# A change to a kernel

A Trainium2 kernel in raw Bass. Each change is traced through the code before it is run; then its result is given, and at the end why.

## The inputs

From the reference program:

~~~python
kernel_name = 'mk_adaln_ffn_d1_seqx_r4_7bb747'
~~~

The reference program's inputs, by name, type and shape:

~~~text
x: float32 [32, 64, 1024]
itok_B_8_3872: int32 [32]
L0_cond_log_dt: float32 [64]
L0_cond_C: float32 [64, 64, 2]
L0_cond_log_A_real: float32 [64, 64]
L0_cond_A_imag: float32 [64, 64]
L0_cond_D: float32 [64]
L0_ffn_gate_w: float32 [16, 1024]
L0_ffn_u: float32 [1792, 1024]
L0_ffn_g: float32 [1792, 1024]
L0_ffn_d: float32 [1024, 1792]
~~~

## The kernel

This version passes the check below. Parts that the changes do not touch are left out, as marked.

~~~python
import math
from contextlib import ExitStack
import concourse.bass as bass
from concourse import mybir
B, H, L = 32, 64, 1024
N = 64
P = 128
E, INTER, K = 16, 112, 2
TOK = B * H
C = L // P
HG = P // B
G = H // HG
LO = 32
SEG = 3 * LO
KROW = L + P
MT = -(-K * TOK // P) + E - 1
LOG2E = 1.0 / math.log(2.0)
LN2_HI = 0.693359375
LN2_LO = math.log(2.0) - LN2_HI
TWO_PI = 2.0 * math.pi
TWO_PI_HI = 6.28125
TWO_PI_MID = round((TWO_PI - TWO_PI_HI) * 2**20) / 2**20
TWO_PI_LO = TWO_PI - TWO_PI_HI - TWO_PI_MID
ROUND = 1.5 * 2.0**23
PI_IN = 3.1415925
EXP_TERMS = 7
GU = 2 * INTER
LEAST = K * TOK // P
MC = MT + 1
WB = 4
PIECES = ((0, 4), (4, 8), (8, 16), (16, 24), (24, K * G))
NONE = 4 * K * TOK
HALF_DOWN = (P - 1) / (2.0 * P)
def build(nc, x_time, x_rows, lengths, params, skip, gate_t, gu_t, d_t, out):
    fp32, i32, u32 = mybir.dt.float32, mybir.dt.int32, mybir.dt.uint32
    ALU, ACT, AX = mybir.AluOpType, mybir.ActivationFunctionType, mybir.AxisListType
    ctx = ExitStack()
    with ctx:
        def sb(name, shape, dt=fp32):
            return ctx.enter_context(nc.sbuf_tensor(name, shape, dt))
        def pb(name, shape, dt=fp32):
            return ctx.enter_context(nc.psum_tensor(name, shape, dt))
        def sem(name):
            return ctx.enter_context(nc.semaphore(name))
        k_rows = nc.dram_tensor("k_rows", [H, KROW], fp32)
        y_rows = nc.dram_tensor("y_rows", [TOK, L], fp32).ap()
        flat = sb("arena", [P, 2 * HG * L + H * 2 * LO + 2 * HG * C * B + 2 * C * P])
        toep = flat[:, 0:2 * HG * L].rearrange("p (s h l) -> p s h l", s=2, h=HG)
        at = 2 * HG * L
        mag = flat[:, at:at + H * 2 * LO].rearrange("p (h l) -> p h l", h=H)
        at += H * 2 * LO
        u_t = flat[:, at:at + 2 * HG * C * B].rearrange("p (s h n) -> p s h n", s=2, h=HG)
        at += 2 * HG * C * B
        y_t = flat[:, at:at + 2 * C * P].rearrange("p (s c n) -> p s c n", s=2, c=C)
        slot_row = flat[:, 0:K * G * P].rearrange("p (j r) -> p j r", j=K * G)
        slot_hot = flat[:, K * G * (P + 2 * MC):K * G * (P + 3 * MC)].rearrange("p (j n) -> p j n", j=K * G)
        slot_tile = flat[:, K * G * P:K * G * (P + 2 * MC)].rearrange("p (j n) -> p j n", j=K * G)
        par = sb("par", [P, 5, H])
        LOGDT, LOGA, AIM, CRE, CIM = range(5)
# ... lines 60 to 66 left out
        steps = sb("steps", [P, SEG])
        off_turns = sb("off_turns", [P, SEG])
        off_rad = sb("off_rad", [P, SEG])
        phase = sb("phase", [P, 2, HG, SEG])
        turns = sb("turns", [P, 2, HG, SEG])
        angle = sb("angle", [P, 2, HG, SEG])
        wave = sb("wave", [P, 2, HG, SEG])
        am = sb("am", [P, 2, HG, LO])
        am2 = sb("am2", [P, 2, HG, LO])
        bm = sb("bm", [P, 2, HG, LO])
        k_sb = sb("k_sb", [LO, 2, HG, LO])
        zero = sb("zero", [H, P])
        y_tok = sb("y_tok", [P, 2, L])
        mask_t = sb("mask_t", [P, C, B])
        len_i = sb("len_i", [P, B], i32)
        len_f = sb("len_f", [P, B])
        time_col = sb("time_col", [P, C])
        ident = sb("ident", [P, P])
        gate_sb = sb("gate_sb", [P, C, E])
        logits = sb("logits", [P, G, E])
        top_v = sb("top_v", [P, G, 8])
        top_i = sb("top_i", [P, G, 8], u32)
        iota_row = sb("iota_row", [P, P])
        not_before = sb("not_before", [P, P])
        ones = sb("ones", [P, P])
        token_no = sb("token_no", [P, K * G])
        spread = sb("spread", [P, G, E])
        total = sb("total", [P, G])
        top2 = sb("top2", [P, K, G])
        weight = sb("weight", [P, K, G])
        norm = sb("norm", [P, G])
        expert = sb("expert", [P, K, G])
        chosen = sb("chosen", [P, K, G, E])
        both = sb("both", [P, E, G])
# ... lines 101 to 117 left out
        tile_i = sb("tile_i", [P, 2, MC], i32)
        ends_i = sb("ends_i", [P, E], i32)
        w_gu = sb("w_gu", [P, WB * C * GU])
        w_d = sb("w_d", [INTER, WB * L])
        ys = sb("ys", [P, 2, L])
        ys_t = sb("ys_t", [P, 2, C, P])
        weight_now = sb("weight_now", [P, 2])
        silu = sb("silu", [P, 2, INTER])
        hid = sb("hid", [P, 2, INTER])
        hid_t = sb("hid_t", [INTER, 2, P])
        od = sb("od", [P, 2, L])
        conv_ps = pb("conv_ps", [P, HG, 512])
        k_ps = pb("k_ps", [LO, HG, LO])
        later_ps = conv_ps[:, 0, 0:E * G].rearrange("p (e g) -> p e g", e=E)
        count_ps = conv_ps[:, 1, 0:E * G].rearrange("p (e g) -> p e g", e=E)
        table_ps = conv_ps[:, 2, 0:2 * MC]
        down_ps = conv_ps[:, 0:2, :]
        gu_ps = conv_ps[:, 2, 0:GU]
        hid_ps = conv_ps[0:INTER, 3, 0:P]
        log_ps = pb("log_ps", [P, P])
        ytr_ps = pb("ytr_ps", [P, L])
        par_in = sem("par_in")
        len_in = sem("len_in")
        gate_in = sem("gate_in")
        ys_cleared = sem("ys_cleared")
        x_copied = sem("x_copied")
        spare_out = sem("spare_out")
        zero_made = sem("zero_made")
        pads_out = sem("pads_out")
        chain = sem("chain")
        act_chain = sem("act_chain")
        pool_chain = sem("pool_chain")
        half_sin = sem("half_sin")
# ... lines 151 to 154 left out
        coef_made = sem("coef_made")
        consts_made = sem("consts_made")
        mask_ready = sem("mask_ready")
        growth_made = sem("growth_made")
# ... lines 159 to 162 left out
        wave_made = sem("wave_made")
        am_steps = sem("am_steps")
        factors_made = sem("factors_made")
        k_made = sem("k_made")
        k_copied = sem("k_copied")
        k_added = sem("k_added")
        k_stored = [sem(f"k_stored{i}") for i in range(2)]
        toep_in = [sem(f"toep_in{i}") for i in range(2)]
        toep_first = [[sem(f"toep_first{p}_{h}") for h in range(HG)] for p in range(2)]
        u_in = [sem(f"u_in{i}") for i in range(2)]
        conv_done = sem("conv_done")
        conv_read = sem("conv_read")
        log_done = sem("log_done")
        post_done = sem("post_done")
        ytr_read = sem("ytr_read")
        log_read = sem("log_read")
        top_made = sem("top_made")
        y_stored = [sem(f"y_stored{i}") for i in range(2)]
        starts_marked = sem("starts_marked")
        top_found = sem("top_found")
        spread_made = sem("spread_made")
        spread_exp = sem("spread_exp")
        chosen_made = sem("chosen_made")
        counted = sem("counted")
        hot_made = sem("hot_made")
        hot_row_made = sem("hot_row_made")
        hot_weight_made = sem("hot_weight_made")
        hot_token_made = sem("hot_token_made")
# ... lines 191 to 208 left out
        w_in = [sem(f"w_in{i}") for i in range(WB)]
        gathered = [sem(f"gathered{i}") for i in range(2)]
        scattered = [sem(f"scattered{i}") for i in range(2)]
        block = ctx.enter_context(nc.Block())
        def tiles_in_use(eng):
            return eng.value_load(ends_i[0:1, E - 1:E], min_val=LEAST, max_val=MT)
        def pairs(eng, used, pair):
            with eng.Fori(1, (LEAST - 1) // 2 + 1) as i:
                pair(i)
            with eng.Fori((LEAST - 1) // 2 + 1, (MT - 3) // 2) as i:
                with eng.If(used >= 2 * i + 1):
                    pair(i)
        def first_step(s):
            return min(s - (s + 1) % 2, MT - 2)
        def hs(g):
            return bass.ds(g * HG, HG)
        @block.sync
        def _(sp):
            sp.dma_start(par[:, :, :], params).then_inc(par_in, 16)
            sp.dma_start(skip_row[:, :], skip).then_inc(par_in, 16)
            sp.dma_start(len_i[:, :], lengths.partition_broadcast(P)).then_inc(len_in, 16)
            sp.dma_start(gate_sb[:, :, :], gate_t).then_inc(gate_in, 16)
            def copy_x(q):
                part = slice(q * (TOK // 4), (q + 1) * (TOK // 4))
                sp.dma_start(out[part, :], x_rows[part, :]).then_inc(x_copied, 16)
            sp.wait_ge(ys_cleared, 1)
            sp.dma_start(out[TOK:, :], ys[:, 0, :]).then_inc(spare_out, 16)
            sp.wait_ge(zero_made, 1)
            sp.dma_start(k_rows.ap()[:, 0:P - 1], zero[:, 0:P - 1]).then_inc(pads_out, 16)
            for q in range(3):
                copy_x(q)
            sp.wait_ge(pads_out, 16)
            def load_expert(e):
                s = e % WB
                sp.dma_start(w_gu[:, s * C * GU:(s + 1) * C * GU], gu_t[e]).then_inc(w_in[s], 16)
                sp.dma_start(w_d[:, s * L:(s + 1) * L], d_t[e]).then_inc(w_in[s], 16)
            for g in range(G):
                p, i = g % 2, g // 2
                sp.wait_ge(k_added, g + 1)
                sp.dma_start(bass.AP(k_rows, g * HG * KROW + P - 1, [[LO, LO], [KROW, HG], [1, LO]]),
                             k_sb[:, p, :, :]).then_inc(k_stored[p], 16)
                if g >= 2:
                    sp.wait_ge(conv_done, (g - 1) * HG)
                sp.dma_start(u_t[:, p, :, :], x_time[:, g * HG:(g + 1) * HG, :]).then_inc(u_in[p], 16)
                sp.wait_ge(k_stored[p], 16 * (i + 1))
                if g < 2:
                    for h in range(HG):
                        sp.dma_start(toep[:, p, h, :], bass.AP(k_rows, (g * HG + h) * KROW, [[1, P], [1, L]])
                                     ).then_inc(toep_first[p][h], 16)
                else:
                    sp.dma_start(toep[:, p, :, :], bass.AP(k_rows, g * HG * KROW, [[1, P], [KROW, HG], [1, L]])
                                 ).then_inc(toep_in[p], 16)
            for e in range(WB):
                load_expert(e)
            copy_x(3)
            for e in range(WB):
                sp.wait_ge(w_in[e % WB], 32)
                sp.sem_inc(weights_ready, 1)
            sp.wait_ge(ends_made, 1)
            sp.wait_ge(lists_made, 1)
            for e in range(WB, E):
                end = sp.value_load(ends_i[0:1, e - WB:e - WB + 1], min_val=1, max_val=MT)
                sp.wait_ge(down_done, end)
                load_expert(e)
                sp.wait_ge(w_in[e % WB], 32 * (e // WB + 1))
                sp.sem_inc(weights_ready, 1)
        @block.gpsimd
        def _(pool):
            made = [0]
            def link(ins):
                made[0] += 1
                ins.then_inc(pool_chain, 1)
                pool.wait_ge(pool_chain, made[0])
            nc.gpsimd.memset(zero[:, :], 0.0).then_inc(zero_made, 1)
            for k, m in ((0, LO), (1, LO), (2, 1)):
                nc.gpsimd.iota(steps[:, k * LO:(k + 1) * LO], [[m, LO]], base=0, channel_multiplier=0,
                               allow_small_or_imprecise_dtypes=True)
            nc.gpsimd.iota(time_col[:, :], [[P, C]], base=0, channel_multiplier=1,
                           allow_small_or_imprecise_dtypes=True)
            nc.gpsimd.iota(iota_row[:, :], [[1, P]], base=0, channel_multiplier=0,
                           allow_small_or_imprecise_dtypes=True)
            nc.gpsimd.iota(token_no[:, :], [[0, K], [P, G]], base=1, channel_multiplier=1,
                           allow_small_or_imprecise_dtypes=True)
            nc.gpsimd.iota(spare[:, :], [[0, 1]], base=TOK + 1, channel_multiplier=1,
                           allow_small_or_imprecise_dtypes=True)
            nc.gpsimd.memset(ys[:, :, :], 0.0).then_inc(ys_cleared, 1)
            nc.gpsimd.memset(ones[:, :], 1.0)
            link(nc.gpsimd.memset(not_before[:, :], 0.0))
            nc.gpsimd.affine_select(out=not_before[:, :], in_=not_before[:, :], compare_op=ALU.is_gt, fill=-1.0,
                                    base=0, pattern=[[1, P]], channel_multiplier=-1)
            link(nc.gpsimd.memset(ident[:, :], 0.0))
            nc.gpsimd.affine_select(out=ident[:, :], in_=ident[:, :], compare_op=ALU.not_equal, fill=1.0,
                                    base=0, pattern=[[-1, P]], channel_multiplier=1).then_inc(consts_made, 1)
            pool.wait_ge(consts_made, 1)
            pool.wait_ge(decay_made, 1)
            def growth(lo, hi):
                nc.gpsimd.tensor_tensor(mag[:, lo:hi, :], decay[:, lo:hi].unsqueeze(2).to_broadcast([P, hi - lo, 2 * LO]),
                                        steps[:, LO:].unsqueeze(1).to_broadcast([P, hi - lo, 2 * LO]),
                                        ALU.mult).then_inc(growth_made, 1)
            growth(0, 2 * HG)
            def phases(g, p, first):
                if not first:
                    pool.wait_ge(angle_made, g - 1)
                nc.gpsimd.tensor_tensor(phase[:, p, :, :],
                                        omega[:, hs(g)].unsqueeze(2).to_broadcast([P, HG, SEG]),
                                        steps[:, :].unsqueeze(1).to_broadcast([P, HG, SEG]),
                                        ALU.mult).then_inc(phase_made, 1)
            def factors(g, p, first):
                pool.wait_ge(wave_made, g + 1)
                if not first:
                    pool.wait_ge(k_made, g - 1)
                bc = [P, HG, LO]
                nc.gpsimd.tensor_tensor(am[:, p, :, :], wave[:, p, :, 0:LO],
                                        cs_re[:, hs(g)].unsqueeze(2).to_broadcast(bc), ALU.mult).then_inc(am_steps, 1)
                nc.gpsimd.tensor_tensor(am2[:, p, :, :], wave[:, p, :, LO:2 * LO],
                                        cs_im[:, hs(g)].unsqueeze(2).to_broadcast(bc), ALU.mult).then_inc(am_steps, 1)
                nc.gpsimd.tensor_tensor(bm[:, p, :, :], wave[:, p, :, 2 * LO:], mag[:, hs(g), LO:],
                                        ALU.mult).then_inc(am_steps, 1)
                pool.wait_ge(am_steps, 4 * g + 3)
                nc.gpsimd.tensor_tensor(am[:, p, :, :], am[:, p, :, :], am2[:, p, :, :], ALU.add).then_inc(am_steps, 1)
                pool.wait_ge(am_steps, 4 * g + 4)
                nc.gpsimd.tensor_tensor(am[:, p, :, :], am[:, p, :, :], mag[:, hs(g), 0:LO],
                                        ALU.mult).then_inc(factors_made, 1)
            pool.wait_ge(omega_made, 1)
# ... lines 333 to 335 left out
            link(nc.gpsimd.tensor_tensor(tmp[:, 23, :], par[:, AIM, :], par[:, AIM, :], ALU.mult))
            nc.gpsimd.tensor_tensor(tmp[:, 22, :], tmp[:, 22, :], tmp[:, 23, :], ALU.add).then_inc(square_made, 1)
            growth(2 * HG, H)
            link(nc.gpsimd.memset(not_first[:, :, :], 1.0))
            nc.gpsimd.memset(not_first[:, :, 0:1], 0.0).then_inc(starts_marked, 1)
            pool.wait_ge(coef_made, 1)
            pool.wait_ge(mag_made, 1)
# ... lines 343 to 362 left out
            def gather(t):
                if t >= 2:
                    pool.wait_ge(turned, t - 1)
                nc.gpsimd.indirect_dma_start(
                    out=ys[:, t % 2, :], out_offset=None, in_=y_rows,
                    in_offset=bass.IndirectOffsetOnAxis(ap=from_row[:, t:t + 1], axis=0),
                    bounds_check=TOK - 1, oob_is_err=False).then_inc(gathered[t % 2], 16)
            def scatter(t):
                pool.wait_ge(od_act, t + 1)
                pool.wait_ge(od_dve, t + 1)
                if t >= 1:
                    pool.wait_ge(scattered[(t - 1) % 2], 16 * ((t - 1) // 2 + 1))
                nc.gpsimd.indirect_dma_start(
                    out=out, out_offset=bass.IndirectOffsetOnAxis(ap=to_row[:, t:t + 1], axis=0),
                    in_=od[:, t % 2, :], in_offset=None, compute_op=ALU.add,
                    bounds_check=TOK + P - 1, oob_is_err=True).then_inc(scattered[t % 2], 16)
            pool.wait_ge(sources_made, 1)
            for p in range(2):
                pool.wait_ge(y_stored[p], 16 * (G // 2))
            gather(0)
            gather(1)
# ... lines 384 to 407 left out
        def _(act):
            act.wait_ge(growth_made, 1)
            nc.scalar.activation(mag[:, 0:2 * HG, :], mag[:, 0:2 * HG, :], ACT.Exp).then_inc(mag_made, 1)
            act.wait_ge(trig_in, 1)
            nc.scalar.activation(tmp[:, 10, :], tmp[:, 9, :], ACT.Sin, scale=0.5)
            nc.scalar.activation(tmp[:, 11, :], tmp[:, 9, :], ACT.Sin).then_inc(half_sin, 1)
            def waves(g, p, first):
                act.wait_ge(angle_made, g + 1)
                if not first:
                    act.wait_ge(factors_made, g - 1)
                nc.scalar.activation(wave[:, p, :, :], angle[:, p, :, :], ACT.Sin).then_inc(wave_made, 1)
            def rows_out(g, p, i, first):
                act.wait_ge(post_done, g + 1)
                if not first:
                    act.wait_ge(y_stored[p], 16 * i)
                nc.scalar.copy(y_tok[:, p, :], ytr_ps[:, :]).then_inc(ytr_read, 1)
                act.wait_ge(ytr_read, g + 1)
                act.dma_start(y_rows[bass.ds(g * P, P), :], y_tok[:, p, :]).then_inc(y_stored[p], 16)
            for g in range(2):
                waves(g, g % 2, True)
            act.wait_ge(growth_made, 2)
            nc.scalar.activation(mag[:, 2 * HG:, :], mag[:, 2 * HG:, :], ACT.Exp).then_inc(mag_made, 1)
            for g in range(2, 5):
                waves(g, g % 2, False)
            for p in range(2):
                rows_out(p, p, 0, True)
                waves(5 + p, 1 - p, False)
            with act.Fori(1, (G - 6) // 2) as i:
                for p in range(2):
                    rows_out(2 * i + p, p, i, False)
                    waves(2 * i + 5 + p, 1 - p, False)
            for g in range(G - 6, G):
                rows_out(g, g % 2, g // 2, False)
                if g + 5 < G:
                    waves(g + 5, (g + 5) % 2, False)
            act.wait_ge(spread_made, 2)
            nc.scalar.activation(spread[:, :, :], spread[:, :, :], ACT.Exp)
            nc.scalar.activation(top2[:, :, :], top2[:, :, :], ACT.Exp).then_inc(spread_exp, 1)
            nc.scalar.activation(silu[:, 0, 0:1], len_f[:, 0:1], ACT.Silu)
            def turn_half(t, p, first):
                act.wait_ge(turned, t + 1)
                if not first:
                    act.wait_ge(gu_done, t - 1)
                nc.scalar.copy(ys_t[:, p, 0:C // 2, :], ytr_ps[:, 0:L // 2].rearrange("p (c n) -> p c n", n=P)
                               ).then_inc(yst_act, 1)
            def gate(t, p, first):
                act.wait_ge(gu_done, t + 1)
                if not first:
                    act.wait_ge(hid_made, t - 1)
                nc.scalar.activation(silu[:, p, :], gu_ps[:, 0:INTER], ACT.Silu).then_inc(silu_made, 1)
            def weigh_half(t, p, i, first):
                act.wait_ge(down_done, t + 1)
                act.wait_ge(weight_copied, t + 1)
                if not first:
                    act.wait_ge(scattered[p], 16 * i)
                nc.scalar.mul(od[:, p, 0:L // 2], down_ps[:, 0, :], weight_now[:, p:p + 1]).then_inc(od_act, 1)
            turn_half(0, 0, True)
# ... lines 465 to 472 left out
            def pair(i):
                for p in (1, 0):
                    gate(2 * i + 2 - p, p, False)
                    turn_half(2 * i + 3 - p, 1 - p, False)
                    weigh_half(2 * i + 1 - p, 1 - p, i, False)
            act.wait_ge(ends_made, 1)
            used = tiles_in_use(act)
            pairs(act, used, pair)
# ... lines 481 to 488 left out
        def _(dve):
            made = [0]
            def link(ins):
                made[0] += 1
                ins.then_inc(chain, 1)
                dve.wait_ge(chain, made[0])
            def tt(out, a, b, op):
                link(nc.vector.tensor_tensor(out, a, b, op))
            def ts(out, a, s1, s2, op0, op1):
                link(nc.vector.tensor_scalar(out, a, s1, s2, op0, op1))
            def stt(out, a, s, b, op0, op1):
                link(nc.vector.scalar_tensor_tensor(out, a, s, b, op0, op1))
            def t(i, n=1):
                return tmp[:, i, :] if n == 1 else tmp[:, i:i + n, :]
# ... lines 503 to 530 left out
            def angles(g, p, first):
                dve.wait_ge(phase_made, g + 1)
                off_t = off_turns[:, :].unsqueeze(1).to_broadcast([P, HG, SEG])
                off_r = off_rad[:, :].unsqueeze(1).to_broadcast([P, HG, SEG])
                ph, tu, an = phase[:, p, :, :], turns[:, p, :, :], angle[:, p, :, :]
                nc.vector.scalar_tensor_tensor(tu, ph, 1.0 / TWO_PI, off_t, ALU.mult, ALU.add).then_inc(angle_steps, 1)
                dve.wait_ge(angle_steps, 6 * g + 1)
                nc.vector.tensor_scalar(tu, tu, ROUND, ROUND, ALU.add, ALU.subtract).then_inc(angle_steps, 1)
                dve.wait_ge(angle_steps, 6 * g + 2)
                if not first:
                    dve.wait_ge(wave_made, g - 1)
                nc.vector.scalar_tensor_tensor(an, tu, -TWO_PI_HI, ph, ALU.mult, ALU.add).then_inc(angle_steps, 1)
                dve.wait_ge(angle_steps, 6 * g + 3)
                nc.vector.scalar_tensor_tensor(an, tu, -TWO_PI_MID, an, ALU.mult, ALU.add).then_inc(angle_steps, 1)
                dve.wait_ge(angle_steps, 6 * g + 4)
                nc.vector.scalar_tensor_tensor(an, tu, -TWO_PI_LO, an, ALU.mult, ALU.add).then_inc(angle_steps, 1)
                dve.wait_ge(angle_steps, 6 * g + 5)
                nc.vector.tensor_tensor(an, an, off_r, ALU.add).then_inc(angle_steps, 1)
                dve.wait_ge(angle_steps, 6 * g + 6)
                nc.vector.tensor_scalar(an, an, PI_IN, -PI_IN, ALU.min, ALU.max).then_inc(angle_made, 1)
# ... lines 551 to 580 left out
            def kernel_rows(g, p, i, first):
                dve.wait_ge(k_made, g + 1)
                if not first:
                    dve.wait_ge(k_stored[p], 16 * i)
                nc.vector.tensor_copy(k_sb[:, p, :, :], k_ps[:, :, :]).then_inc(k_copied, 1)
                dve.wait_ge(k_copied, g + 1)
                nc.vector.tensor_tensor(k_sb[0:1, p, :, 0], k_sb[0:1, p, :, 0], skip_row[0:1, hs(g)],
                                        ALU.add).then_inc(k_added, 1)
            def outputs(g, p, first):
                if not first:
                    dve.wait_ge(post_done, g - 1)
                for h in range(HG):
                    dve.wait_ge(conv_done, g * HG + h + 1)
                    nc.vector.tensor_tensor(y_t[:, p, :, h * B:(h + 1) * B],
                                            conv_ps[:, h, 0:C * B].rearrange("p (c b) -> p c b", c=C),
                                            mask_t[:, :, :], ALU.mult).then_inc(conv_read, 1)
            def router(g):
                dve.wait_ge(log_done, g + 1)
                nc.vector.tensor_copy(logits[:, bass.ds(g, 1), :], log_ps[:, 0:E].unsqueeze(1)).then_inc(log_read, 1)
            def choose(lo, hi):
                for g in range(lo, hi):
                    nc.vector.max(top_v[:, g, :], logits[:, g, :]).then_inc(top_found, 1)
                dve.wait_ge(top_found, hi)
                for g in range(lo, hi):
                    nc.vector.max_index(top_i[:, g, :], top_v[:, g, :], logits[:, g, :]).then_inc(top_made, 1)
                dve.wait_ge(top_made, hi)
                n = hi - lo
                link(nc.vector.tensor_copy(expert[:, :, lo:hi], top_i[:, lo:hi, 0:K].rearrange("p g k -> p k g")))
                for k in range(K):
                    tt(chosen[:, k, lo:hi, :], expert[:, k, lo:hi].unsqueeze(2).to_broadcast([P, n, E]),
                       iota_row[:, 0:E].unsqueeze(1).to_broadcast([P, n, E]), ALU.is_equal)
                nc.vector.tensor_tensor(both[:, :, lo:hi].rearrange("p e g -> p g e"), chosen[:, 0, lo:hi, :],
                                        chosen[:, 1, lo:hi, :], ALU.add).then_inc(chosen_made, 1)
                tt(spread[:, lo:hi, :], logits[:, lo:hi, :], top_v[:, lo:hi, 0:1].to_broadcast([P, n, E]), ALU.subtract)
                nc.vector.tensor_tensor(top2[:, :, lo:hi], top_v[:, lo:hi, 0:K].rearrange("p g k -> p k g"),
                                        top_v[:, lo:hi, 0].unsqueeze(1).to_broadcast([P, K, n]),
                                        ALU.subtract).then_inc(spread_made, 1)
            dve.wait_ge(len_in, 16)
            dve.wait_ge(consts_made, 1)
            link(nc.vector.tensor_copy(len_f[:, :], len_i[:, :]))
            for c in range(C):
                last = nc.vector.tensor_scalar(mask_t[:, c, :], len_f[:, :], time_col[:, c:c + 1], None,
                                               ALU.is_gt, ALU.bypass)
            last.then_inc(mask_ready, 1)
            kernel_rows(0, 0, 0, True)
            angles(1, 1, True)
            angles(2, 0, False)
            kernel_rows(1, 1, 0, True)
            angles(3, 1, False)
            dve.wait_ge(mask_ready, 1)
            kernel_rows(2, 0, 1, False)
            outputs(0, 0, True)
            angles(4, 0, False)
            kernel_rows(3, 1, 1, False)
            outputs(1, 1, True)
            router(0)
            angles(5, 1, False)
            with dve.Fori(1, (G - 4) // 2) as i:
                for p in range(2):
                    kernel_rows(2 * i + 2 + p, p, i + 1, False)
                    outputs(2 * i + p, p, False)
                    router(2 * i + p - 1)
                    angles(2 * i + 4 + p, p, False)
            for g in range(G - 4, G):
                if g + 2 < G:
                    kernel_rows(g + 2, g % 2, (g + 2) // 2, False)
                if g == G - 1:
                    dve.wait_ge(log_read, G - 2)
                    choose(0, G - 2)
                outputs(g, g % 2, False)
                router(g - 1)
            router(G - 1)
            dve.wait_ge(log_read, G)
            choose(G - 2, G)
            dve.wait_ge(starts_marked, 1)
            dve.wait_ge(counted, 1)
            link(nc.vector.tensor_tensor_scan(run[:, :, :].rearrange("p e g -> p (e g)"),
                                              not_first[:, :, :].rearrange("p e g -> p (e g)"),
                                              conv_ps[:, 1, 0:E * G], 0.0, ALU.mult, ALU.add))
            ts(tiles[:, :], run[:, :, G - 1], 1.0 / P, HALF_DOWN, ALU.mult, ALU.add)
            ts(tiles[:, :], tiles[:, :], ROUND, ROUND, ALU.add, ALU.subtract)
            ts(tiles[:, :], tiles[:, :], 1.0, None, ALU.max, ALU.bypass)
            link(nc.vector.tensor_tensor_scan(ends[:, :], ones[:, 0:E], tiles[:, :], 0.0, ALU.mult, ALU.add))
            nc.vector.tensor_copy(ends_i[:, :], ends[:, :]).then_inc(ends_made, 1)
            tt(starts[:, :], ends[:, :], tiles[:, :], ALU.subtract)
            dve.wait_ge(spread_exp, 1)
            link(nc.vector.reduce_sum(total[:, :], spread[:, :, :], AX.X))
            link(nc.vector.reciprocal(total[:, :], total[:, :]))
            tt(weight[:, :, :], top2[:, :, :], total[:, :].unsqueeze(1).to_broadcast([P, K, G]), ALU.mult)
            tt(norm[:, :], weight[:, 0, :], weight[:, 1, :], ALU.add)
            link(nc.vector.reciprocal(norm[:, :], norm[:, :]))
            tt(weight[:, :, :], weight[:, :, :], norm[:, :].unsqueeze(1).to_broadcast([P, K, G]), ALU.mult)
            tt(dest[:, :, :], run[:, :, :], later_ps, ALU.add)
            link(nc.vector.scalar_tensor_tensor(dest[:, :, :], starts[:, :].unsqueeze(2).to_broadcast([P, E, G]),
                                                float(P), dest[:, :, :], ALU.mult, ALU.add))
            for k in range(K):
                tt(chosen[:, k, :, :], chosen[:, k, :, :], dest[:, :, :].rearrange("p e g -> p g e"), ALU.mult)
            link(nc.vector.reduce_sum(slot[:, :], chosen[:, :, :, :].rearrange("p k g e -> p (k g) e"), AX.X))
            ts(slot_q[:, :], slot[:, :], 1.0 / P, -HALF_DOWN, ALU.mult, ALU.add)
            ts(slot_q[:, :], slot_q[:, :], ROUND, ROUND, ALU.add, ALU.subtract)
# ... lines 681 to 708 left out
            def turn_rest(t, p, first):
                dve.wait_ge(turned, t + 1)
                if not first:
                    dve.wait_ge(gu_done, t - 1)
                nc.vector.tensor_copy(ys_t[:, p, C // 2:, :], ytr_ps[:, L // 2:].rearrange("p (c n) -> p c n", n=P)
                                      ).then_inc(yst_dve, 1)
            def hidden(t, p, first):
                dve.wait_ge(silu_made, t + 1)
                if not first:
                    dve.wait_ge(hid_turned, t - 1)
                nc.vector.tensor_tensor(hid[:, p, :], silu[:, p, :], gu_ps[:, INTER:], ALU.mult).then_inc(hid_made, 1)
            def hidden_turned(t, p, first):
                dve.wait_ge(hid_turned, t + 1)
                if not first:
                    dve.wait_ge(down_done, t - 1)
                nc.vector.tensor_copy(hid_t[:, p, :], hid_ps).then_inc(hid_read, 1)
            def weight_of(t, p, first):
                if not first:
                    dve.wait_ge(od_act, t - 1)
                    dve.wait_ge(od_dve, t - 1)
                nc.vector.tensor_copy(weight_now[:, p:p + 1], slot_weight[:, bass.ds(t, 1)]).then_inc(weight_copied, 1)
            def weigh_rest(t, p, i, first):
                dve.wait_ge(down_done, t + 1)
                dve.wait_ge(weight_copied, t + 1)
                if not first:
                    dve.wait_ge(scattered[p], 16 * i)
                nc.vector.tensor_scalar(od[:, p, L // 2:], down_ps[:, 1, :], weight_now[:, p:p + 1], None,
                                        ALU.mult, ALU.bypass).then_inc(od_dve, 1)
# ... lines 737 to 751 left out
            def pair(i):
                for p in (1, 0):
                    weight_of(2 * i + 2 - p, p, False)
                    hidden(2 * i + 2 - p, p, False)
                    turn_rest(2 * i + 3 - p, 1 - p, False)
                    weigh_rest(2 * i + 1 - p, 1 - p, i, False)
                    hidden_turned(2 * i + 2 - p, p, False)
            used = tiles_in_use(dve)
            pairs(dve, used, pair)
            with dve.If(used >= MT - 2):
# ... lines 762 to 768 left out
                weigh_rest(MT - 1, (MT - 1) % 2, (MT - 1) // 2, False)
        @block.tensor
        def _(pe):
            def products(g, p, first):
                pe.wait_ge(factors_made, g + 1)
                if not first:
                    pe.wait_ge(k_copied, g)
                for h in range(HG):
                    last = nc.tensor.matmul(k_ps[:, h, :], am[:, p, h, :], bm[:, p, h, :], start=True, stop=True)
                last.then_inc(k_made, 1)
            def convolve_channel(g, h, p, first):
                if not first:
                    pe.wait_ge(conv_read, g * HG + h - HG + 1)
                for d in range(C):
                    last = nc.tensor.matmul(conv_ps[:, h, d * B:C * B], toep[:, p, h, d * P:(d + 1) * P],
                                            u_t[:, p, h, 0:(C - d) * B], start=(d == 0), stop=(d == C - 1))
                last.then_inc(conv_done, 1)
            def convolve_first(g, between):
                pe.wait_ge(u_in[g], 16)
                for h in range(HG):
                    pe.wait_ge(toep_first[g][h], 16)
                    convolve_channel(g, h, g, g == 0)
                    if h == 0:
                        between()
            def convolve(g, p, i):
                pe.wait_ge(u_in[p], 16 * (i + 1))
                pe.wait_ge(toep_in[p], 16 * i)
                for h in range(HG):
                    convolve_channel(g, h, p, False)
            def stay_awake(n):
                for _ in range(n):
                    nc.tensor.matmul(log_ps[:, :], ones[:, :], ones[:, :], start=True, stop=True)
            def post(g, p, first):
                pe.wait_ge(conv_read, g * HG + HG)
                if not first:
                    pe.wait_ge(log_read, g)
                for c in range(C):
                    last = nc.tensor.matmul(log_ps[:, 0:E], y_t[:, p, c, :], gate_sb[:, c, :],
                                            start=(c == 0), stop=(c == C - 1))
                last.then_inc(log_done, 1)
                if not first:
                    pe.wait_ge(ytr_read, g)
                for c in range(C):
                    last = nc.tensor.transpose(ytr_ps[:, c * P:(c + 1) * P], y_t[:, p, c, :], ident[:, :])
                last.then_inc(post_done, 1)
            pe.wait_ge(gate_in, 16)
            pe.wait_ge(consts_made, 1)
            pe.wait_ge(coef_made, 1)
            stay_awake(4)
            products(0, 0, True)
            stay_awake(21)
            convolve_first(0, lambda: products(1, 1, False))
            for g in range(2, 4):
                products(g, g % 2, False)
            convolve_first(1, lambda: None)
            post(0, 0, True)
            products(4, 0, False)
            with pe.Fori(1, (G - 4) // 2) as i:
                for p in range(2):
                    convolve(2 * i + p, p, i)
                    post(2 * i + p - 1, 1 - p, False)
                    products(2 * i + 3 + p, 1 - p, False)
            for g in range(G - 4, G):
                convolve(g, g % 2, g // 2)
                post(g - 1, (g - 1) % 2, False)
                if g + 3 < G:
                    products(g + 3, (g + 3) % 2, False)
            post(G - 1, (G - 1) % 2, False)
            pe.wait_ge(log_read, G)
            stay_awake(8)
            pe.wait_ge(chosen_made, 2)
            nc.tensor.matmul(later_ps, not_before[:, :], both[:, :, :], start=True, stop=True)
            nc.tensor.matmul(count_ps, ones[:, :], both[:, :, :], start=True, stop=True).then_inc(counted, 1)
            pe.wait_ge(ends_made, 1)
            stay_awake(16)
            for q, (lo, hi) in enumerate(PIECES):
                pe.wait_ge(hot_row_made, q + 1)
                pe.wait_ge(hot_weight_made, q + 1)
                pe.wait_ge(hot_token_made, q + 1)
                for j in range(lo, hi):
                    last = nc.tensor.matmul(table_ps, slot_row[:, j, :], slot_tile[:, j, :],
                                            start=(j == 0), stop=(j == K * G - 1))
            last.then_inc(table_made, 1)
            stay_awake(20)
            def gate_up(t, p):
                buf = pe.value_load(tile_i[0:1, 0, bass.ds(t, 1)], min_val=0, max_val=WB - 1)
                need = pe.value_load(tile_i[0:1, 1, bass.ds(t, 1)], min_val=1, max_val=E)
                pe.wait_ge(weights_ready, need)
                pe.wait_ge(yst_act, t + 1)
                pe.wait_ge(yst_dve, t + 1)
                for c in range(C):
                    last = nc.tensor.matmul(gu_ps, ys_t[:, p, c, :], w_gu[:, bass.ds(buf * (C * GU) + c * GU, GU)],
                                            start=(c == 0), stop=(c == C - 1))
                last.then_inc(gu_done, 1)
            def turn(t, p, i):
                pe.wait_ge(gathered[p], 16 * (i + 1))
                for c in range(C):
                    last = nc.tensor.transpose(ytr_ps[:, c * P:(c + 1) * P], ys[:, p, c * P:(c + 1) * P], ident[:, :])
                last.then_inc(turned, 1)
            def down(t, p, first):
                buf = pe.value_load(tile_i[0:1, 0, bass.ds(t, 1)], min_val=0, max_val=WB - 1)
                pe.wait_ge(hid_read, t + 1)
                if not first:
                    pe.wait_ge(od_act, t)
                    pe.wait_ge(od_dve, t)
                for n in range(2):
                    last = nc.tensor.matmul(down_ps[:, n, :], hid_t[:, p, :],
                                            w_d[:, bass.ds(buf * L + n * (L // 2), L // 2)], start=True, stop=True)
                last.then_inc(down_done, 1)
            def turn_hidden(t, p):
                pe.wait_ge(hid_made, t + 1)
                nc.tensor.transpose(hid_ps, hid[:, p, :], ident[:, :]).then_inc(hid_turned, 1)
            turn(0, 0, 0)
            pe.wait_ge(experts_made, 1)
# ... lines 883 to 893 left out
            def pair(i):
                for p in (1, 0):
                    gate_up(2 * i + 2 - p, p)
                    turn(2 * i + 3 - p, 1 - p, i + 1)
                    down(2 * i + 1 - p, 1 - p, False)
                    turn_hidden(2 * i + 2 - p, p)
# ... lines 900 to 909 left out
def kernel(x, itok_B_8_3872, L0_cond_log_dt, L0_cond_C, L0_cond_log_A_real, L0_cond_A_imag, L0_cond_D,
# ... lines 911 to 917 left out
    arrays = {
# ... lines 919 to 921 left out
        "params": np.tile(np.stack([np.broadcast_to(np.asarray(L0_cond_log_dt), (N, H)),
# ... lines 923 to 931 left out
    ins = [nc.dram_tensor(name, a.shape, mybir.dt.from_np(a.dtype), kind="ExternalInput").ap()
           for name, a in arrays.items()]
    out = nc.dram_tensor("out", (TOK + P, L), mybir.dt.float32, kind="ExternalOutput").ap()
# ... lines 935 to 938 left out
~~~

## The check

Each version is built for the chip and then run in the instruction-level simulator with its race detector on. The run must end, and the outputs must be finite and agree with the reference within bounds. A version can fail by a data race, a semaphore race, a deadlock, NaN or inf, wrong values, a read of memory that it has not written, or a refusal by the build. The simulator fills memory that was never written with NaN and refuses most reads of bytes that still belong to an earlier tile.

## Change 1, to the kernel above

~~~diff
--- before.py
+++ after.py
@@ -25,6 +25,8 @@
 PI_IN = 3.1415925
 EXP_TERMS = 7
 GU = 2 * INTER
+IG = P + E
+IGS = 512 // IG
 LEAST = K * TOK // P
 MC = MT + 1
 WB = 4
@@ -82,7 +84,8 @@
         len_f = sb("len_f", [P, B])
         time_col = sb("time_col", [P, C])
         ident = sb("ident", [P, P])
-        gate_sb = sb("gate_sb", [P, C, E])
+        ident_gate = sb("ident_gate", [P, C, IG])
+        log_parts = sb("log_parts", [P, C, E])
         logits = sb("logits", [P, G, E])
         top_v = sb("top_v", [P, G, 8])
         top_i = sb("top_i", [P, G, 8], u32)
@@ -127,15 +130,16 @@
         hid_t = sb("hid_t", [INTER, 2, P])
         od = sb("od", [P, 2, L])
         conv_ps = pb("conv_ps", [P, HG, 512])
-        k_ps = pb("k_ps", [LO, HG, LO])
+        k_bank = pb("k_bank", [P, HG, LO])
+        k_ps = k_bank[0:LO, :, :]
         later_ps = conv_ps[:, 0, 0:E * G].rearrange("p (e g) -> p e g", e=E)
         count_ps = conv_ps[:, 1, 0:E * G].rearrange("p (e g) -> p e g", e=E)
         table_ps = conv_ps[:, 2, 0:2 * MC]
         down_ps = conv_ps[:, 0:2, :]
         gu_ps = conv_ps[:, 2, 0:GU]
         hid_ps = conv_ps[0:INTER, 3, 0:P]
-        log_ps = pb("log_ps", [P, P])
-        ytr_ps = pb("ytr_ps", [P, L])
+        turn_ps = pb("turn_ps", [P, -(-C // IGS), 512])
+        ytr_ps = turn_ps[:, 0:2, :].rearrange("p b n -> p (b n)")
         par_in = sem("par_in")
         len_in = sem("len_in")
         gate_in = sem("gate_in")
@@ -172,7 +176,7 @@
         u_in = [sem(f"u_in{i}") for i in range(2)]
         conv_done = sem("conv_done")
         conv_read = sem("conv_read")
-        log_done = sem("log_done")
+        log_made = sem("log_made")
         post_done = sem("post_done")
         ytr_read = sem("ytr_read")
         log_read = sem("log_read")
@@ -218,6 +222,11 @@
             with eng.Fori((LEAST - 1) // 2 + 1, (MT - 3) // 2) as i:
                 with eng.If(used >= 2 * i + 1):
                     pair(i)
+        def turned_parts():
+            full = C // IGS
+            for b, n, c in ((0, full, IGS), (full, 1, C - full * IGS)):
+                both_of = turn_ps[:, b:b + n, 0:c * IG].rearrange("p b (c n) -> p b c n", n=IG)
+                yield b * IGS, n * c, both_of[:, :, :, 0:P], both_of[:, :, :, P:]
         def first_step(s):
             return min(s - (s + 1) % 2, MT - 2)
         def hs(g):
@@ -227,7 +236,7 @@
             sp.dma_start(par[:, :, :], params).then_inc(par_in, 16)
             sp.dma_start(skip_row[:, :], skip).then_inc(par_in, 16)
             sp.dma_start(len_i[:, :], lengths.partition_broadcast(P)).then_inc(len_in, 16)
-            sp.dma_start(gate_sb[:, :, :], gate_t).then_inc(gate_in, 16)
+            sp.dma_start(ident_gate[:, :, P:], gate_t).then_inc(gate_in, 16)
             def copy_x(q):
                 part = slice(q * (TOK // 4), (q + 1) * (TOK // 4))
                 sp.dma_start(out[part, :], x_rows[part, :]).then_inc(x_copied, 16)
@@ -297,8 +306,10 @@
             nc.gpsimd.affine_select(out=not_before[:, :], in_=not_before[:, :], compare_op=ALU.is_gt, fill=-1.0,
                                     base=0, pattern=[[1, P]], channel_multiplier=-1)
             link(nc.gpsimd.memset(ident[:, :], 0.0))
-            nc.gpsimd.affine_select(out=ident[:, :], in_=ident[:, :], compare_op=ALU.not_equal, fill=1.0,
-                                    base=0, pattern=[[-1, P]], channel_multiplier=1).then_inc(consts_made, 1)
+            link(nc.gpsimd.affine_select(out=ident[:, :], in_=ident[:, :], compare_op=ALU.not_equal, fill=1.0,
+                                         base=0, pattern=[[-1, P]], channel_multiplier=1))
+            nc.gpsimd.tensor_copy(ident_gate[:, :, 0:P], ident[:, :].unsqueeze(1).to_broadcast([P, C, P])
+                                  ).then_inc(consts_made, 1)
             pool.wait_ge(consts_made, 1)
             pool.wait_ge(decay_made, 1)
             def growth(lo, hi):
@@ -420,8 +431,9 @@
                 act.wait_ge(post_done, g + 1)
                 if not first:
                     act.wait_ge(y_stored[p], 16 * i)
-                nc.scalar.copy(y_tok[:, p, :], ytr_ps[:, :]).then_inc(ytr_read, 1)
-                act.wait_ge(ytr_read, g + 1)
+                for c, n, y, _ in turned_parts():
+                    nc.scalar.copy(y_tok[:, p, c * P:(c + n) * P], y).then_inc(ytr_read, 1)
+                act.wait_ge(ytr_read, 2 * g + 2)
                 act.dma_start(y_rows[bass.ds(g * P, P), :], y_tok[:, p, :]).then_inc(y_stored[p], 16)
             for g in range(2):
                 waves(g, g % 2, True)
@@ -595,8 +607,12 @@
                                             conv_ps[:, h, 0:C * B].rearrange("p (c b) -> p c b", c=C),
                                             mask_t[:, :, :], ALU.mult).then_inc(conv_read, 1)
             def router(g):
-                dve.wait_ge(log_done, g + 1)
-                nc.vector.tensor_copy(logits[:, bass.ds(g, 1), :], log_ps[:, 0:E].unsqueeze(1)).then_inc(log_read, 1)
+                dve.wait_ge(post_done, g + 1)
+                for c, n, _, part in turned_parts():
+                    nc.vector.tensor_copy(log_parts[:, c:c + n, :], part).then_inc(log_read, 1)
+                dve.wait_ge(log_read, 2 * g + 2)
+                nc.vector.reduce_sum(logits[:, bass.ds(g, 1), :], log_parts[:, :, :].rearrange("p c e -> p e c"),
+                                     AX.X).then_inc(log_made, 1)
             def choose(lo, hi):
                 for g in range(lo, hi):
                     nc.vector.max(top_v[:, g, :], logits[:, g, :]).then_inc(top_found, 1)
@@ -645,12 +661,12 @@
                 if g + 2 < G:
                     kernel_rows(g + 2, g % 2, (g + 2) // 2, False)
                 if g == G - 1:
-                    dve.wait_ge(log_read, G - 2)
+                    dve.wait_ge(log_made, G - 2)
                     choose(0, G - 2)
                 outputs(g, g % 2, False)
                 router(g - 1)
             router(G - 1)
-            dve.wait_ge(log_read, G)
+            dve.wait_ge(log_made, G)
             choose(G - 2, G)
             dve.wait_ge(starts_marked, 1)
             dve.wait_ge(counted, 1)
@@ -795,28 +811,24 @@
                 pe.wait_ge(toep_in[p], 16 * i)
                 for h in range(HG):
                     convolve_channel(g, h, p, False)
-            def stay_awake(n):
+            def stay_awake(n, bank):
                 for _ in range(n):
-                    nc.tensor.matmul(log_ps[:, :], ones[:, :], ones[:, :], start=True, stop=True)
+                    nc.tensor.matmul(bank, ones[:, :], ones[:, :], start=True, stop=True)
             def post(g, p, first):
                 pe.wait_ge(conv_read, g * HG + HG)
                 if not first:
-                    pe.wait_ge(log_read, g)
+                    pe.wait_ge(log_read, 2 * g)
+                    pe.wait_ge(ytr_read, 2 * g)
                 for c in range(C):
-                    last = nc.tensor.matmul(log_ps[:, 0:E], y_t[:, p, c, :], gate_sb[:, c, :],
-                                            start=(c == 0), stop=(c == C - 1))
-                last.then_inc(log_done, 1)
-                if not first:
-                    pe.wait_ge(ytr_read, g)
-                for c in range(C):
-                    last = nc.tensor.transpose(ytr_ps[:, c * P:(c + 1) * P], y_t[:, p, c, :], ident[:, :])
+                    last = nc.tensor.matmul(turn_ps[:, c // IGS, c % IGS * IG:(c % IGS + 1) * IG], y_t[:, p, c, :],
+                                            ident_gate[:, c, :], start=True, stop=True)
                 last.then_inc(post_done, 1)
             pe.wait_ge(gate_in, 16)
             pe.wait_ge(consts_made, 1)
             pe.wait_ge(coef_made, 1)
-            stay_awake(4)
+            stay_awake(4, turn_ps[:, 2, 0:P])
             products(0, 0, True)
-            stay_awake(21)
+            stay_awake(21, turn_ps[:, 2, 0:P])
             convolve_first(0, lambda: products(1, 1, False))
             for g in range(2, 4):
                 products(g, g % 2, False)
@@ -834,13 +846,13 @@
                 if g + 3 < G:
                     products(g + 3, (g + 3) % 2, False)
             post(G - 1, (G - 1) % 2, False)
-            pe.wait_ge(log_read, G)
-            stay_awake(8)
+            pe.wait_ge(log_read, 2 * G)
+            stay_awake(8, k_bank[:, :, :])
             pe.wait_ge(chosen_made, 2)
             nc.tensor.matmul(later_ps, not_before[:, :], both[:, :, :], start=True, stop=True)
             nc.tensor.matmul(count_ps, ones[:, :], both[:, :, :], start=True, stop=True).then_inc(counted, 1)
             pe.wait_ge(ends_made, 1)
-            stay_awake(16)
+            stay_awake(16, k_bank[:, :, :])
             for q, (lo, hi) in enumerate(PIECES):
                 pe.wait_ge(hot_row_made, q + 1)
                 pe.wait_ge(hot_weight_made, q + 1)
@@ -849,7 +861,7 @@
                     last = nc.tensor.matmul(table_ps, slot_row[:, j, :], slot_tile[:, j, :],
                                             start=(j == 0), stop=(j == K * G - 1))
             last.then_inc(table_made, 1)
-            stay_awake(20)
+            stay_awake(20, k_bank[:, :, :])
             def gate_up(t, p):
                 buf = pe.value_load(tile_i[0:1, 0, bass.ds(t, 1)], min_val=0, max_val=WB - 1)
                 need = pe.value_load(tile_i[0:1, 1, bass.ds(t, 1)], min_val=1, max_val=E)
~~~

### Trace

1. Hunks in order.
- Constants: IG = 128+16 = 144, IGS = 512//144 = 3.
- SBUF: `gate_sb` becomes `ident_gate` [128, 8, 144], and `log_parts` [128, 8, 16] is new.
- PSUM: `k_ps` becomes partitions 0:32 of `k_bank` [128, 4, 32]. `log_ps` and the old `ytr_ps` become `turn_ps` [128, 3, 512], with `ytr_ps` a flat view of its banks 0 and 1.
- Semaphore `log_done` goes and `log_made` comes.
- Helper `turned_parts` yields views of `turn_ps`.
- SP: the gate load goes to columns 128:144 of `ident_gate`.
- Pool: the `ident` select is linked, then copied into columns 0:128, and the copy raises `consts_made`.
- ACT `rows_out`: two copies per group, so `ytr_read` counts 2 per group.
- DVE `router`: two copies (`log_read` +2) and a `reduce_sum` (`log_made` +1). The `choose` waits move to `log_made`.
- PE `post`: eight matmuls of 144 columns replace eight accumulating matmuls and eight transposes. `stay_awake` takes a bank.

2. PSUM space. `conv_ps` takes 4 banks, `k_bank` 512 bytes (one bank if padded) and `turn_ps` 3 banks, which is 8. The old sum with padding was 4+1+1+2 = 8. A matmul output of 144 fp32 is 576 bytes. Per bank three of them take 432 columns, so c = 2 ends at 432, c = 5 ends at 432 of bank 1, and c = 7 ends at 288 of bank 2. None crosses a bank. The space closes.

3. SBUF growth: `gate_sb` was 512 bytes per partition, `ident_gate` is 4608 and `log_parts` 512. About 4.5 KiB is added. The whole total cannot be formed, since declarations are left out.

4. Is `ident_gate` complete before PE reads it? The DMA writes columns 128: under `gate_in`, and PE waits `gate_in` 16. Pool now does `link(affine_select)`, so the following `tensor_copy` reads a finished `ident` even across Q7 cores. `consts_made` rises on that copy and PE waits for it. The two writers touch disjoint columns. Closed.

5. Values of `post`. The output is `y_t.T @ [I | gate_c]`: 128 columns of transposed y and 16 of partial logits. Each matmul has `start=True, stop=True`. The Trainium skill's PSUM page says a `first_mm` clears the bits of the whole bank, not data, so c = 1 leaves the data of c = 0 intact and nothing accumulates across it. The sum over c is formed by `reduce_sum` over "p e c". This is the same dot product in another order.

6. The views. For (0, 2, 3), `turn_ps[:, 0:2, 0:432]` becomes [128, 2, 3, 144], giving y [128, 2, 3, 128] and part [128, 2, 3, 16], with c = 0, n = 6. For (2, 1, 2) it gives [128, 1, 2, ...], with c = 6, n = 2. Order b, c matches c = 0..7. Destinations are `y_tok[:, p, 0:768]` and `log_parts[:, 0:6, :]`: 768 and 96 elements, equal counts but different ranks. Could the build refuse this? `stay_awake` likewise writes `k_bank[:, :, :]` [128, 4, 32] from a 128-column operand, and `reduce_sum` writes [128, 1, 16]. The Trainium skill does not say whether the builder compares shapes; no printed line decides it. It stays a lesser risk. Three free dims per operand are few, and only ACT, DVE and PE touch PSUM.

7. `post` against its readers. `post(g)` waits `log_read` and `ytr_read` at 2*g. For g = 1 that is 2 and 2: both copies of group 0 by DVE and ACT. For g = 8, 16; for g = 15, 30. Each semaphore has one incrementing engine in order. DVE itself waits `log_read` 2*g+2 before the reduction. The next group's copies into `log_parts` are issued after that `reduce_sum` on the same queue, without a wait on `log_made`. That is a write after a read on DVE; the Vector page's warning concerns a read after a write, and that case has a wait.

8. Does merging the log and transpose phases make a cycle? DVE `router(g-1)` follows `outputs(g)` and now needs `post(g-1)`, thus `ytr_read` from `rows_out(g-2)`. ACT reaches that after `waves(g+2)`, needing `angles(g+2)`. In the loop DVE has already issued `angles(g+3)` before `router(g-1)`. For g = 1, `router(0)` needs only `post(0)`, which has no read waits. For the last, `post(15)` waits `log_read` 30, raised by `router(14)`, issued before `router(15)`. No cycle.

9. `choose(0, 14)` waits `log_made` 14. Before it, `router(13)` was issued at g = 14, so 14 is reachable. `choose(14, 16)` waits 16. Both order the logits reads.

10. `stay_awake` banks. The first 25 matmuls write bank 2 of `turn_ps`, which has no reader until `post(0)`. Later ones write `k_bank`, after `log_read` 32. DVE issued `kernel_rows(15)`, with its own `k_copied` wait, before those routers, so its reading is over. FFN `turn(0)` writes banks 0 and 1; `gathered` follows both `y_stored` counts, hence all ACT copies, and `log_read` 32 covers DVE. Closed.

11. Now the two readers of `turn_ps` against each other. ACT: `act.wait_ge(post_done, g + 1)` then `nc.scalar.copy(y_tok[...], y)` over banks 0 and 1, then bank 2. DVE: `dve.wait_ge(post_done, g + 1)` then `nc.vector.tensor_copy(log_parts[...], part)` over the same banks 0 and 1, then bank 2. Does anything order these? ACT never waits `log_read` and DVE never waits `ytr_read`. At g = 0 the increment to 1 frees both. ACT's 768 columns take long, and DVE's 96 columns fall within that time if it arrives meanwhile. Before the change ACT read `ytr_ps` and DVE read `log_ps`, which were separate tensors.

12. Do two reads matter? The bytes are disjoint columns and nobody writes. But the PSUM page states that ScalarE read with VectorE read on one bank and quadrant raises `PSUM_COLLISION`, also at disjoint columns, and that colliding reads mostly return wrong data. All 128 partitions are used by both, so every quadrant is shared. The FFN part keeps the rule: `turn_half` reads bank 0 and `turn_rest` bank 1, and `hidden` reads `gu_ps` only after `silu_made`. `rows_out` and `router` break it in all 16 groups. The follow-up `reduce_sum` does not help, since it reads SBUF.

13. Weighing. Values and counts close. The unordered ACT and DVE reads of the same three banks are present in every group, whatever the schedule; whether the detector reports a read beside a read is the doubt. Ahead of it in time, the build could object to unequal operand ranks, which no printed line shows. The likeliest outcome is a reported PSUM bank conflict between `rows_out` and `router` at group 0.

Verdict before the run: it fails with a data race (chance of passing: 36 in 100).

### Result

The version failed with a data race.

~~~text
PsumBankConflict: PSUM bank conflict (core 0): Activation READ(turn_ps) and the earlier DVE READ(turn_ps) both use PSUM bank 5, partitions 0-31, and nothing orders them: the earlier instruction is DVE instruction #126 and engine Activation is only synchronized with DVE instructions through #119.
Prior Instruction I-1693 : DVE TensorCopy wait:S[post_done]>=1 out=[dt.float32@log_parts_set:[[128, 128], [1, 96]]] in=[dt.float32@turn_ps_set+128:[[1536, 128], [512, 2], [144, 3], [1, 16]]]  update:S[log_read]++1
Current Instruction I-1180 : ACT TensorCopy wait:S[post_done]>=1 out=[dt.float32@y_tok_set:[[2048, 128], [1, 768]]] in=[dt.float32@turn_ps_set:[[1536, 128], [512, 2], [144, 3], [1, 128]]]  update:S[ytr_read]++1
~~~

## Trying a fix

Steps 11 and 12 found this: bank 5 is bank 0 of `turn_ps`; ACT's copy and DVE's #126 both wait only on `post_done`, with nothing between them. `rows_out` must wait for `router`'s two `log_read` increments. Step 7's unguarded reuse of `log_parts` gets a wait too.

~~~diff
--- before.py
+++ after.py
@@ -430,4 +430,5 @@
             def rows_out(g, p, i, first):
                 act.wait_ge(post_done, g + 1)
+                act.wait_ge(log_read, 2 * g + 2)
                 if not first:
                     act.wait_ge(y_stored[p], 16 * i)
@@ -614,4 +615,5 @@
                 nc.vector.reduce_sum(logits[:, bass.ds(g, 1), :], log_parts[:, :, :].rearrange("p c e -> p e c"),
                                      AX.X).then_inc(log_made, 1)
+                dve.wait_ge(log_made, g + 1)
             def choose(lo, hi):
                 for g in range(lo, hi):
~~~

ACT reads group g only after both DVE copies; `router(g + 1)` needs `post(g + 1)`, which waits for both ACT copies, so the engines alternate. The risk is a cycle: `router(g)` needs `rows_out(g - 1)` and waves up to g + 4, all issued before `rows_out(g)`, though Pool's loop is left out. The added `log_made` wait follows its own increment. Wrong values from the views remain a small hidden risk. Chance of passing: 85 in 100.

The patched version passed the check.

The run confirms that ACT's wait for `router`'s copies removes the conflict and closes no cycle; the patched version was not run on a chip. It cures the fault and keeps the merged matmuls, but gives up the overlap of the two engines' reads. A wait in `router` for `ytr_read` at `2 * g + 2` would be another place. The try's "waves up to g + 4" is one too many: by the printed lines `router(g)` needs waves only up to g + 3, and its conclusion stands.

The `log_made` wait was not tested alone. "Step 7's unguarded reuse" is too wide. Between `router(13)` and `router(14)`, `choose` comes after a wait for `log_made` 14. Up to `router(12)`, DVE waits between two routers for `angle_steps` or `k_copied`, raised by its own instructions that follow the `reduce_sum` in its queue. Only `router(12)` to `router(13)` and `router(14)` to `router(15)` have no such wait.

## Why change 1 failed

The rule goes by bank and quadrant, and counts reads against reads; it comes from the message and the Trainium skill's PSUM page alike. In the kernel before the change, ACT read `ytr_ps` and DVE read `log_ps`, separate tensors in separate banks.

A chip would be harmed if the reads overlapped in time: the page measures `PSUM_COLLISION`, mostly with wrong data. This kernel on a chip: not run.

The trace in hindsight. The forecast was right, by the real cause. Step 11 decided it, and step 12 brought in the rule for reads.

Step 7 overstates: "without a wait on `log_made`". At g = 15, `dve.wait_ge(log_made, G - 2)` stands between `router(13)` and `router(14)`; the other groups have no wait on `log_made` in the failing version, and step 7 also misses the waits on `angle_steps` and `k_copied` that guard the reuse up to `router(12)`. Whether the detector would object at the two places left, before `router(13)` and before `router(15)`, stays open, since the patched version adds the wait together with the other one.

The result settles step 13's doubt, "whether the detector reports a read beside a read": it does. It also settles step 6's doubt on unequal ranks: the program was built, and the message prints the 96-element output as one run. The patched version's pass bears out the values of the views in steps 5 and 6. Step 11's remark on timing is a guess that the finding does not need.

To carry over. When a change packs two results into one PSUM tensor, list every engine that reads or writes each bank and look for an ordering by semaphores between them: ScalarE and VectorE reads of one bank and quadrant conflict even at disjoint columns.
